# A change to a kernel

A Trainium2 kernel in raw Bass. Each change is traced through the code before it is run; then its result is given, and at the end why.

## The inputs

From the reference program:

~~~python
kernel_name = 'mk_adaln_d2_jaxref_r8_e24b9f'
~~~

The reference program's inputs, by name, type and shape:

~~~text
L0_attn_x: float32 [4, 1024, 128]
L0_attn_W_dq: float32 [32, 128]
L0_attn_W_uq: float32 [128, 32]
L0_attn_W_dkv: float32 [32, 128]
L0_attn_W_uk: float32 [128, 32]
L0_attn_W_uv: float32 [128, 32]
L0_attn_W_o: float32 [128, 128]
L0_ffn_weight: float32 [128, 128]
L0_ffn_bias: float32 [128]
L0_c: float32 [4, 128]
L0_wmod: float32 [128, 768]
L1_attn_wq: float32 [128, 128]
L1_attn_wk: float32 [128, 128]
L1_attn_wv: float32 [128, 128]
L1_attn_wo: float32 [128, 128]
L1_ffn_gamma: float32 [128]
L1_ffn_beta: float32 [128]
L1_ffn_w_q: float32 [2048, 128]
L1_ffn_keys: float32 [8, 32, 2, 128]
L1_ffn_key_in: float32 [1024, 128]
L1_ffn_key_out: float32 [1024, 128]
L1_c: float32 [4, 128]
L1_wmod: float32 [128, 768]
~~~

## The kernel

This version passes the check below. Parts that the changes do not touch are left out, as marked.

~~~python
from contextlib import ExitStack
import numpy as np
import concourse.bass as bass
from concourse import mybir
F32 = mybir.dt.float32
BF16 = mybir.dt.bfloat16
F16 = mybir.dt.float16
U32 = mybir.dt.uint32
U16 = mybir.dt.uint16
ALU = mybir.AluOpType
ACT = mybir.ActivationFunctionType
AX = mybir.AxisListType
P = 128
B, T, C = 4, 1024, 128
TOK = B * T
NT = TOK // P
TB = T // P
CH = 512
NCH = TOK // CH
NH, DH = 16, 8
# ... lines 21 to 32 left out
EB = 16
EA = NE // EB
# ... lines 35 to 41 left out
def setup(nc, ctx, d, k):
    def sb(name, shape, dt=F32):
        return ctx.enter_context(nc.sbuf_tensor(name, shape, dt))
# ... lines 45 to 51 left out
    k.key_in_t = sb("key_in_t", [P, EB, EA])
    k.key_out = sb("key_out", [P, EB, C])
# ... lines 54 to 66 left out
    def sb(name, shape, dt=F32):
        return ctx.enter_context(nc.sbuf_tensor(name, shape, dt))
# ... lines 69 to 81 left out
def weights(nc, d, k):
    with ExitStack() as ctx:
        def sb(name, shape, dt=F32):
            return ctx.enter_context(nc.sbuf_tensor(name, shape, dt))
        def sem(name):
            return ctx.enter_context(nc.semaphore(name))
# ... lines 88 to 100 left out
        kin = sb("kin", [EA, EB, C])
# ... lines 102 to 121 left out
        with nc.Block() as block:
# ... lines 123 to 145 left out
            def _(act):
# ... lines 147 to 153 left out
                act.dma_start(kin[:, :, :], d["L1_ffn_key_in"].rearrange("(a b) c -> a b c", b=EB)).then_inc(loaded, 16)
                for half in range(2):
                    act.dma_start(k.key_out[half * EA:(half + 1) * EA, :, :],
                                  d["L1_ffn_key_out"].rearrange("(a b) c -> a b c", b=EB)).then_inc(loaded, 16)
# ... lines 158 to 162 left out
                nc.scalar.activation(sil[:, 0, :], pb[0][:, 0:2 * B], ACT.Exp, scale=-1.0).then_inc(e_neg, 1)
# ... lines 164 to 175 left out
            def _(pe):
# ... lines 177 to 190 left out
                for b in range(EB):
# ... lines 192 to 204 left out
                for layer in range(2):
                    for j in range(6):
                        at = (6 * layer + j) * B
                        last = nc.tensor.matmul(pb[0][:, at:at + B], wmod[:, layer, j * C:(j + 1) * C],
# ... lines 209 to 221 left out
            def _(dve):
# ... lines 223 to 231 left out
                for j, w in enumerate((k.w_q1, k.w_k1)):
# ... lines 233 to 235 left out
                    nc.vector.tensor_scalar(turn[:, :, 0], src[:, :, 1], -1.0, None, ALU.mult)
# ... lines 237 to 254 left out
                nc.vector.tensor_tensor(sil[:, 3, :], pb[0][:, 0:2 * B], sil[:, 2, :], ALU.mult).then_inc(taken, 1)
# ... lines 256 to 266 left out
                for j in (0, 3):
                    g = rows[:, :, j, :]
                    nc.vector.tensor_scalar(gsign[:, j // 3, :, :], g, 0.0, 2.0, ALU.is_ge, ALU.mult)
                    link(nc.vector.scalar_tensor_tensor(out=gabs[:, j // 3, :, :], in0=g, scalar=-1.0, in1=g,
                                                        op0=ALU.mult, op1=ALU.max))
                link(nc.vector.tensor_scalar(gabs[:, :, :, :], gabs[:, :, :, :], 0.25, None, ALU.max))
                nc.vector.tensor_scalar(rows[:, :, 2, :], rows[:, :, 2, :], 1.0, None, ALU.add)
                for j in (0, 3):
                    ins = nc.vector.scalar_tensor_tensor(out=rows[:, :, j, :], in0=gsign[:, j // 3, :, :], scalar=-1.0,
                                                         in1=gabs[:, j // 3, :, :], op0=ALU.add, op1=ALU.mult)
# ... lines 277 to 279 left out
def norm_stats(nc, dve, k, link, b, var_ready):
    at = slice(b * TB, (b + 1) * TB)
# ... lines 282 to 284 left out
    mean = [k.stats[:, at, 1], k.stats[:, at, 4]]
    m2 = [k.stats[:, at, 2], k.stats[:, at, 5]]
    total, diff, dev, square = (k.tmp[:, i, at] for i in range(4))
# ... lines 288 to 290 left out
    nc.vector.tensor_scalar(k.mean[:, at], total, 0.5, None, ALU.mult)
    nc.vector.tensor_tensor(square, diff, diff, ALU.mult)
    link(nc.vector.tensor_scalar(dev, dev, 1.0 / C, EPS, ALU.mult, ALU.add))
    nc.vector.scalar_tensor_tensor(out=total, in0=square, scalar=0.25, in1=dev,
                                   op0=ALU.mult, op1=ALU.add).then_inc(var_ready, 1)
def norm_root(nc, pool, k, var_ready, rstd_ready, batches=range(B)):
    for b in batches:
        at = slice(b * TB, (b + 1) * TB)
        pool.wait_ge(var_ready, b + 1)
        nc.gpsimd.tensor_tensor(k.rstd[:, at], k.tmp[:, 0, at], k.half[:, at], ALU.pow).then_inc(rstd_ready, 1)
# ... lines 301 to 307 left out
        self.engine, self.sem, self.count = engine, sem, 0
# ... lines 309 to 312 left out
def normalise(nc, dve, k, out, tile, rows=CH // P):
    for j in range(rows):
        last = nc.vector.tensor_scalar(out[:, j, :], k.X[:, bass.ds(tile + j, 1), :].rearrange("p a c -> p (a c)"),
                                       k.mean[:, bass.ds(tile + j, 1)], k.rstd[:, bass.ds(tile + j, 1)],
                                       ALU.subtract, ALU.mult)
# ... lines 318 to 322 left out
def load_operands(sp, k, batch, g):
    at = bass.ds(batch * T, T)
    chans = slice(g * QH * DH, (g + 1) * QH * DH)
    for op, scratch in ((k.qop, k.qs), (k.kop, k.ks)):
        for i in range(PARTS):
            for j in range(PARTS):
                r = PARTS * DH * i + DH * j
                sp.dma_start(op[g][r:r + DH, :, :], scratch[i if op is k.qop else j, chans, at]
                             .rearrange("(h d) t -> d h t", d=DH)).then_inc(k.loaded[g], 16)
def project(nc, d, k, layer):
    with ExitStack() as ctx:
        def sb(name, shape, dt=F32):
            return ctx.enter_context(nc.sbuf_tensor(f"{name}_{layer}", shape, dt))
        def sem(name):
            return ctx.enter_context(nc.semaphore(f"{name}_{layer}"))
# ... lines 338 to 363 left out
        with nc.Block() as block:
            @block.sync
            def _(sp):
                if rope:
                    sp.dma_start(trig[:, :, :], d["trig"]).then_inc(trig_in, 16)
                for it in range(NCH // 2):
# ... lines 370 to 376 left out
                    if it == NCH // 2 - 2:
                        sp.wait_ge(op_clear, NG)
                        load_operands(sp, k, 0, 0)
                for u in range(2):
                    for w in range(2):
                        sp.wait_ge(stored[u][w], 16 * (NCH // 2))
            @block.vector
            def _(dve):
# ... lines 385 to 394 left out
                def pair(it, first, last):
                    for u in range(2):
# ... lines 397 to 401 left out
                        if rope:
                            for w in range(2):
# ... lines 404 to 406 left out
                                nc.vector.tensor_tensor(turn[w][:, 0, :], bank_q[w],
                                                        trig[:, 0, u * CH:(u + 1) * CH], ALU.mult)
                                nc.vector.tensor_tensor(turn[w][:, 1, :], bank_r[w],
                                                        trig[:, 1, u * CH:(u + 1) * CH], ALU.mult).then_inc(dve_free, 1)
# ... lines 411 to 422 left out
                each(dve, NCH // 2, pair)
            @block.tensor
            def _(pe):
# ... lines 426 to 453 left out
                each(pe, NCH // 2, pair)
            @block.scalar
            def _(act):
                def modulate(it, u, free):
# ... lines 458 to 461 left out
                    nc.scalar.activation(ht[u % 2][:, :], k.bank[u % 2], ACT.Identity,
                                         bias=k.mod_c[:, layer, 0, bass.ds(it + u // 2, 1)],
                                         scale=k.mod_c[:, layer, 1, bass.ds(it + u // 2, 1)]).then_inc(h_ready, 1)
                def pair(it, first, last):
                    for u in range(2):
                        if not (last and u == 1):
                            modulate(it, u + 1, first and u == 0)
                        for w in range(2):
# ... lines 470 to 474 left out
                            nc.scalar.activation(parts[u][w][:, 0, :], turn[w][:, 2, :] if rope else bank_q[w],
                                                 ACT.Copy).then_inc(hi_ready, 1)
                        act.wait_ge(proj_done, 6 * it + (3 * u + 3))
                        nc.scalar.activation(k.V[:, bass.ds((2 * it + u) * (CH // P), CH // P), :],
                                             bank_v.rearrange("p (n c) -> p n c", c=C), ACT.Copy).then_inc(act_free, 1)
                        for w in range(2):
                            act.wait_ge(rest_ready, 4 * it + (2 * u + w + 1))
                            nc.scalar.activation(parts[u][w][:, 1, :], rest[u][w][:, :], ACT.Copy).then_inc(mid_ready, 1)
                modulate(0, 0, True)
                each(act, NCH // 2, pair)
            @block.gpsimd
            def _(pool):
# ... lines 487 to 501 left out
                each(pool, NCH // 2, pair)
# ... lines 503 to 527 left out
def attention(nc, k, layer):
    with ExitStack() as ctx:
        def sb(name, shape, dt=F32):
            return ctx.enter_context(nc.sbuf_tensor(f"{name}_{layer}", shape, dt))
        def sem(name):
            return ctx.enter_context(nc.semaphore(f"{name}_{layer}"))
# ... lines 534 to 567 left out
        with nc.Block() as block:
# ... lines 569 to 589 left out
            def _(pool):
# ... lines 591 to 613 left out
                def add_output(it, g, job):
# ... lines 615 to 621 left out
                    nc.gpsimd.tensor_tensor(y, y, bcast(gate, 1, TB), ALU.mult).then_inc(gated, 1)
# ... lines 623 to 645 left out
            def _(dve):
                def maxima(quad, job, bank0, first, between=None):
                    for n, (h, heads, t, k0, w) in enumerate(PIECES):
                        if between and n == EARLY:
                            between()
                        at = ring_job(n) if between else n
                        dst = (neg_max[:, h:h + heads, t] if t < HALF
                               else neg_two[:, k0 // CH, h:h + heads, t - HALF])
                        dve.wait_ge(ring_full, job + (at + 1))
                        nc.vector.tensor_reduce(dst, ring[(bank0 + at) % RING][:, 0:heads * w]
                                                .rearrange("p (h k) -> p h k", h=heads), AX.X, ALU.max,
                                                negate=True).then_inc(ring_read, 1)
                    dve.wait_ge(ring_read, job + (at + 1))
# ... lines 659 to 670 left out
                    dve.wait_ge(ring_full, job + (at + 2))
                    if not first:
                        dve.wait_ge(max_in, 16 * quad)
                    nc.vector.tensor_copy(max_t[:, :], ring[(bank0 + at + 1) % RING][0:MAXROWS, 0:P // 2]
                                          .bitcast(BF16)).then_inc(ring_read, 1)
                def divide(job, bank0, tile, g, count):
                    for m in range(2):
# ... lines 678 to 682 left out
                        nc.vector.tensor_tensor(dst.rearrange("p n (h c) -> p n h c", c=DH), view[:, :, :, 0:DH],
                                                bcast(recip[:, m, :, :], 3, DH), ALU.mult).then_inc(ring_read, 1)
# ... lines 685 to 701 left out
            def _(act):
                act.sem_inc(exped, 2)
                act.sem_inc(out_ready, 1)
                def exp(it, g, n):
# ... lines 706 to 711 left out
                    nc.scalar.activation(probs[:, n % PBUF, lo:T], score[n % 2][:, lo:T], ACT.Exp,
                                         scale=float(DH) ** -0.5).then_inc(exped, 1)
                for n in range(LEAD):
                    exp(0, 0, n)
                def batch(it, last):
                    for g in range(NG):
# ... lines 718 to 725 left out
                        nc.scalar.activation(out_sb[:, :], k.psum[:, 2 * T:3 * T], ACT.Copy).then_inc(out_ready, 1)
# ... lines 727 to 730 left out
            def _(pe):
                def form(g, piece, job, bank, first):
                    h, heads, t, k0, w = piece
# ... lines 734 to 750 left out
                def turn_out(it, g, job, bank, m):
                    pe.wait_ge(out_ready, QB * it + (g + 1))
                    pe.wait_ge(ring_read, job - 1)
                    for n in range(TB // 2):
                        at = (m * (TB // 2) + n) * P
                        last = nc.tensor.transpose(ring[bank][:, n * P:(n + 1) * P], out_sb[:, at:at + P],
# ... lines 757 to 790 left out
                def form_next(it, g, pieces, between=lambda: None):
                    job, bank0 = job0(it, g)
                    for i, piece in enumerate(pieces):
                        if piece == 0:
                            pe.wait_ge(loaded[(g + 1) % NG], LOADS * it + LOADS * (1 + (g + 1) // NG))
                        if piece == EARLY:
                            turn_outs(it, g, job, bank0, EARLY)
                        at = ring_job(piece)
                        form((g + 1) % NG, PIECES[piece], job + at, (bank0 + at) % RING, False)
# ... lines 800 to 821 left out
                for n, piece in enumerate(PIECES):
                    form(0, piece, n, n % RING, n < RING)
# ... lines 824 to 845 left out
def block_linear(nc, k):
    BLK = 32
    NB = C // BLK
# ... lines 849 to 853 left out
    with ExitStack() as ctx:
        def sb(name, shape, dt=F32):
            return ctx.enter_context(nc.sbuf_tensor(name, shape, dt))
        def sem(name):
            return ctx.enter_context(nc.semaphore(name))
# ... lines 859 to 868 left out
        scale = sb("l_scale", [P, TB, NB])
# ... lines 870 to 887 left out
        with nc.Block() as block:
            @block.vector
            def _(dve):
                link = Chain(dve, chain)
                norm_stats(nc, dve, k, link, 0, var_ready)
                def quantise(src, dst, n, meanwhile=lambda: None):
# ... lines 894 to 898 left out
                    link(nc.vector.tensor_scalar(flat(scale), flat(amax), 1.0 / FP6_MAX, TINY, ALU.mult, ALU.max))
                    link(nc.vector.reciprocal(flat(inv), flat(scale)))
                    v, p, e, o, r, ro = (t[:, 0:n, :] for t in (val, power, even, odd, rnd, rnd_odd))
                    quantise.done += 1
                    link(nc.vector.tensor_tensor(blocks(v), blocks(src), bcast(flat(inv), 2, BLK), ALU.mult))
                    link(nc.vector.tensor_scalar(p.bitcast(U32), v.bitcast(U32), EXPONENT, None, ALU.bitwise_and))
                    nc.vector.tensor_scalar(o, p, 1.0, ODD, ALU.max, ALU.mult).then_inc(odd_ready, 1)
                    link(nc.vector.tensor_scalar(e, p, 1.0, MAGIC, ALU.max, ALU.mult))
# ... lines 907 to 911 left out
                    nc.vector.tensor_tensor(blocks(dst), blocks(r), bcast(flat(scale), 2, BLK),
                                            ALU.mult).then_inc(xd_ready, 1)
# ... lines 914 to 936 left out
            def _(pool):
                def modulate(b):
                    pool.wait_ge(h_ready, b + 1)
                    t = h[b % 2][:, :, :]
                    nc.gpsimd.tensor_tensor(t, t, bcast(k.mod_t[:, 0, b, 2, :], 1, TB), ALU.mult).then_inc(hm_ready, 1)
# ... lines 942 to 949 left out
                def update(b):
# ... lines 951 to 953 left out
                    nc.gpsimd.tensor_tensor(t, t, bcast(k.mod_t[:, 0, b, 3, :], 1, TB), ALU.mult).then_inc(added, 1)
# ... lines 955 to 968 left out
            def _(act):
                for n in range(B + 1):
                    act.wait_ge(turned, n + 1)
                    if n == 0:
                        nc.scalar.activation(wd_t[:, :], turn[:, 0:C], ACT.Copy).then_inc(xt_ready, 1)
                    else:
                        nc.scalar.activation(xd_t[:, :], turn, ACT.Copy).then_inc(xt_ready, 1)
# ... lines 976 to 992 left out
def project_out(nc, k):
    with ExitStack() as ctx:
        def sb(name, shape, dt=F32):
            return ctx.enter_context(nc.sbuf_tensor(name, shape, dt))
        def sem(name):
            return ctx.enter_context(nc.semaphore(name))
# ... lines 999 to 1004 left out
        with nc.Block() as block:
            @block.tensor
            def _(pe):
# ... lines 1008 to 1015 left out
                for c in range(NCH):
# ... lines 1017 to 1024 left out
                project_chunk(NCH - 1)
            @block.scalar
            def _(act):
                for c in range(NCH):
# ... lines 1029 to 1031 left out
                    nc.scalar.activation(yt[c % 2][:, :], turn[c % 2], ACT.Copy).then_inc(yt_ready, 1)
            @block.vector
            def _(dve):
                for c in range(NCH):
# ... lines 1036 to 1038 left out
                    nc.vector.tensor_tensor(gated[c % 2][:, :, :], out[c % 2].rearrange("p (n c) -> p n c", c=C),
                                            bcast(k.mod_t[:, 1, c * CH // T, 0, :], 1, R),
                                            ALU.mult).then_inc(gated_ready, 1)
            @block.gpsimd
            def _(pool):
                for c in range(NCH):
# ... lines 1045 to 1053 left out
def expert_input(nc, k, h3_t, affine):
    with ExitStack() as ctx:
        def sb(name, shape, dt=F32):
            return ctx.enter_context(nc.sbuf_tensor(name, shape, dt))
        def sem(name):
            return ctx.enter_context(nc.semaphore(name))
        xn = [sb(f"e_xn{u}", [P, CH // P, C]) for u in range(2)]
        bn = sb("e_bn", [P, NCH, 6])
# ... lines 1062 to 1068 left out
        with nc.Block() as block:
            @block.vector
            def _(dve):
# ... lines 1072 to 1079 left out
                def pair(it, first, last):
                    for u in range(2):
# ... lines 1082 to 1084 left out
                                dve.wait_ge(rstd_ready, it + 2)
                            normalise(nc, dve, k, xn[u], (2 * it + (u + 2)) * (CH // P)).then_inc(xn_ready, 1)
                        dve.wait_ge(h_ready, 2 * it + (u + 1))
                        dve.sem_inc(held, 1)
                        at = nc.vector.bn_stats(bn[:, bass.ds(2 * it + u, 1), :].rearrange("p a s -> p (a s)"),
                                                h3_t[:, bass.ds((2 * it + u) * CH, CH)])
                    return at
                link(each(dve, NCH // 2, pair))
                link(nc.vector.bn_aggr(mv[:, :], bn[:, :, :]))
                nc.vector.tensor_scalar(work[:, 0:1], mv[:, 1:2], EPS, None, ALU.add).then_inc(bn_var, 1)
                dve.wait_ge(bn_root, 1)
                link(nc.vector.tensor_tensor(affine[:, 0:1], work[:, 1:2], k.bn_w[:, 0:1], ALU.mult))
                link(nc.vector.tensor_tensor(work[:, 2:3], mv[:, 0:1], affine[:, 0:1], ALU.mult))
                nc.vector.tensor_tensor(affine[:, 1:2], k.bn_w[:, 1:2], work[:, 2:3], ALU.subtract)
            @block.gpsimd
            def _(pool):
                norm_root(nc, pool, k, var_ready, rstd_ready)
                pool.wait_ge(bn_var, 1)
                nc.gpsimd.tensor_tensor(work[:, 1:2], work[:, 0:1], k.half[:, 0:1], ALU.pow).then_inc(bn_root, 1)
            @block.tensor
            def _(pe):
                def pair(it, first, last):
                    for u in range(2):
                        pe.wait_ge(xn_ready, 2 * it + (u + 1))
                        if not first:
                            pe.wait_ge(h_ready, 2 * it + (u - 1))
                        for j in range(CH // P):
                            ins = nc.tensor.transpose(k.bank[u][:, j * P:(j + 1) * P], xn[u][:, j, :], k.ident[:, :])
                        ins.then_inc(xt_ready, 1)
                each(pe, NCH // 2, pair)
            @block.scalar
            def _(act):
                def pair(it, first, last):
                    for u in range(2):
                        act.wait_ge(xt_ready, 2 * it + (u + 1))
                        act.sem_inc(held, 1)
                        nc.scalar.activation(h3_t[:, bass.ds((2 * it + u) * CH, CH)], k.bank[u], ACT.Identity,
                                             bias=k.mod_c[:, 1, 3, bass.ds(it, 1)],
                                             scale=k.mod_c[:, 1, 4, bass.ds(it, 1)]).then_inc(h_ready, 1)
                each(act, NCH // 2, pair)
PAIRS = [(0, 1, 8), (1, 2, 4), (2, 4, 2), (4, 8, 1)]
CAND = sum((i1 - i0) * n for i0, i1, n in PAIRS)
def experts(nc, d, k, h3_t, affine):
    R = CH // P
    LIST = R * HS
    ROWS = HS * TOPK
    PICKS = LIST * TOPK
    HALF_TOK = CH // 2
    BANKS = 8
    SLOTS = HALF_TOK // BANKS
    PIECES_M = 4
    SPLIT = EA - 12
    SCALE = 1024.0
    ROUND = 1.5 * 2 ** 23 * EB
    X_BANK, E_BANK, P_BANK, Y_BANK = 0, 3, 4, 6
    RING_BANKS = (1, 2, 5)
    with ExitStack() as ctx:
        def sb(name, shape, dt=F32):
            return ctx.enter_context(nc.sbuf_tensor(name, shape, dt))
        def sem(name):
            return ctx.enter_context(nc.semaphore(name))
        xb = sb("x_xb", [P, CH])
        sim = sb("x_sim", [P, R, 2, HS, NK])
        top = sb("x_top", [P, 2, LIST, TOPK])
        ids = sb("x_ids", [P, 2, LIST, TOPK], U16)
        cand = sb("x_cand", [P, LIST, CAND])
        ecand = sb("x_ecand", [P, CAND, LIST], F16)
        best = sb("x_best", [P, LIST, TOPK])
        pick = sb("x_pick", [P, R, TOPK, HS], U16)
        hit = sb("x_hit", [P, CAND, PICKS], F16)
        diff = sb("x_diff", [P, LIST, TOPK])
        expd = sb("x_expd", [P, LIST, TOPK])
        total = sb("x_total", [P, 3, LIST])
        prob = sb("x_prob", [P, R, ROWS])
        prob16 = sb("x_prob16", [P, R, 2, ROWS], F16)
        bias = sb("x_bias", [P, EA - SPLIT + 1])
        e16 = sb("x_e16", [P, CH], F16)
        p16 = sb("x_p16", [P, CH], F16)
        rounded = sb("x_rounded", [P, CH])
        a16 = sb("x_a16", [P, CH], F16)
# ... lines 1165 to 1171 stand in the diff
        bias_ready = sem("x_bias_ready")
        xb_ready = sem("x_xb_ready")
        sim_made = sem("x_sim_made")
        sim_in = sem("x_sim_in")
        sim_used = sem("x_sim_used")
        diff_ready = sem("x_diff_ready")
        exp_ready = sem("x_exp_ready")
        hit_ready = sem("x_hit_ready")
        prob_ready = sem("x_prob_ready")
        e_made = sem("x_e_made")
        e_in = sem("x_e_in")
        p_made = sem("x_p_made")
        p_in = sem("x_p_in")
        a_ready = sem("x_a_ready")
        rows_ready = sem("x_rows_ready")
# ... lines 1187 to 1193 stand in the diff
        x_ready = sem("x_x_ready")
        stored = sem("x_stored")
        def ring_bank(use):
            return k.bank[RING_BANKS[use % len(RING_BANKS)]]
        def first_sum(w):
            return BANKS + 2 * BANKS * w
        def first_dot(w):
            return 2 * BANKS * w
        with nc.Block() as block:
            @block.sync
            def _(sp):
                out = d["out"].rearrange("b (n p) c -> p (b n) c", p=P)
                for w in range(NCH):
                    sp.wait_ge(x_ready, w + 1)
                    sp.dma_start(out[:, w * R:(w + 1) * R, :], k.X[:, w * R:(w + 1) * R, :]).then_inc(stored, 16)
                sp.wait_ge(stored, 16 * NCH)
            @block.gpsimd
            def _(pool):
                for w in range(NCH):
                    pool.wait_ge(yg_ready, w + 1)
                    x = k.X[:, w * R:(w + 1) * R, :]
                    nc.gpsimd.tensor_tensor(x, x, yg[:, :, :], ALU.add).then_inc(x_ready, 1)
            @block.scalar
            def _(act):
                def similar(w):
                    nc.scalar.activation(xb[:, :], h3_t[:, w * CH:(w + 1) * CH], ACT.Identity, bias=affine[:, 1:2],
                                         scale=affine[:, 0:1]).then_inc(xb_ready, 1)
                    if w:
                        act.wait_ge(sim_used, w)
                    for n in range(R):
                        act.wait_ge(sim_made, R * w + (n + 1))
                        nc.scalar.activation(sim[:, n, :, :, :],
                                             k.bank[X_BANK].rearrange("p (s h k) -> p s h k", s=2, h=HS),
                                             ACT.Copy).then_inc(sim_in, 1)
                def exp(w):
                    act.wait_ge(diff_ready, w + 1)
                    nc.scalar.activation(expd[:, :, :], diff[:, :, :], ACT.Exp).then_inc(exp_ready, 1)
                def columns(w):
                    act.wait_ge(e_made, w + 1)
                    if w:
                        act.wait_ge(a_ready, w)
                    nc.scalar.activation(e16[:, :], k.bank[E_BANK], ACT.Copy).then_inc(e_in, 1)
                    act.wait_ge(p_made, w + 1)
# ... lines 1237 to 1259 stand in the diff
                                                   bias=bias[:, a - SPLIT:a - SPLIT + 1])
                    return ins
                def rows(w, first, last, far):
                    act.wait_ge(far_ready, far)
                    mine = hot_a[:, first:last, :]
                    return nc.scalar.activation(mine, mine, ACT.Relu, bias=bias[:, EA - SPLIT:EA - SPLIT + 1],
                                                scale=-1.0)
# ... lines 1267 to 1272 stand in the diff
                            gelu(w, m)
                    distances(MID, EA).then_inc(far_ready, 1)
                    rows(w, SPLIT, MID, 2 * w + 1)
                    if w:
                        for m in range(BANKS // 2, BANKS):
                            gelu(w, m)
                    rows(w, MID, EA, 2 * w + 2).then_inc(rows_ready, 1)
                similar(0)
                for m in range(BANKS):
                    gelu(0, m)
                similar(1)
                exp(0)
                columns(0)
                similar(2)
                act.wait_ge(bias_ready, 1)
                hot_and_gelu(0)
# ... lines 1289 to 1299 stand in the diff
            @block.vector
            def _(dve):
                link = Chain(dve, chain)
                def by_pick(t):
                    return t.rearrange("p (n h) t -> p n t h", n=R)
                def find_top(w, tiles):
                    for n in tiles:
                        dve.wait_ge(sim_in, R * w + (n + 1))
                        for side in range(2):
                            for h in range(HS):
                                ins = nc.vector.max(out=top[:, side, n * HS + h, :], in_=sim[:, n, side, h, :])
                    link(ins)
                    for n in tiles:
                        for side in range(2):
                            for h in range(HS):
                                l = n * HS + h
                                ins = nc.vector.max_index(out=ids[:, side, l, :], in_max=top[:, side, l, :],
                                                          in_values=sim[:, n, side, h, :])
                    return ins
                def choose(w):
                    at = 0
                    for i0, i1, wide in PAIRS:
                        dst = cand[:, :, at:at + (i1 - i0) * wide].rearrange("p l (i j) -> p l i j", j=wide)
                        ins = nc.vector.tensor_tensor(dst, bcast(top[:, 0, :, i0:i1], 3, wide),
                                                      bcast(top[:, 1, :, 0:wide], 2, i1 - i0), ALU.add)
                        at += (i1 - i0) * wide
                    link(ins)
                    for l in range(LIST):
                        ins = nc.vector.max(out=best[:, l, :], in_=cand[:, l, :])
                    link(ins)
                    nc.vector.tensor_tensor(diff[:, :, :], best[:, :, :], best[:, :, 0:1].broadcast_to([P, LIST, TOPK]),
                                            ALU.subtract).then_inc(diff_ready, 1)
                    for n in range(R):
                        for h in range(HS):
                            l = n * HS + h
                            ins = nc.vector.max_index(out=pick[:, n, :, h], in_max=best[:, l, :], in_values=cand[:, l, :])
                    at = 0
                    for i0, i1, wide in PAIRS:
                        for i in range(i0, i1 if wide > 1 else i0 + 1):
                            if wide > 1:
                                x = bcast(ids[:, 0, :, i], 1, wide)
                                y = ids[:, 1, :, 0:wide].rearrange("p l j -> p j l")
                                n = wide
                            else:
                                x = ids[:, 0, :, i0:i1].rearrange("p l i -> p i l")
                                y = bcast(ids[:, 1, :, 0], 1, i1 - i0)
                                n = i1 - i0
                            nc.vector.scalar_tensor_tensor(out=ecand[:, at:at + n, :], in0=x, scalar=float(NK), in1=y,
                                                           op0=ALU.mult, op1=ALU.add)
                            at += n
                    link(ins)
                    for c in range(CAND):
                        ins = nc.vector.tensor_scalar(hit[:, c, :], pick[:, :, :, :].rearrange("p n t h -> p (n t h)"),
                                                      float(c), None, ALU.is_equal)
                    link(ins)
                    ranks = hit[:, :, :].rearrange("p c (n t h) -> p (c n) t h", n=R, t=TOPK)
                    nc.vector.tensor_tensor(ranks, ranks,
                                            bcast(ecand[:, :, :].rearrange("p c (n h) -> p (c n) h", n=R), 2, TOPK),
                                            ALU.mult).then_inc(hit_ready, 1)
                    dve.wait_ge(exp_ready, w + 1)
                    link(nc.vector.tensor_reduce(total[:, 0, :], expd[:, :, :], AX.X, ALU.add))
                    link(nc.vector.tensor_scalar(total[:, 1, :], total[:, 0, :], 1.0 / SCALE, None, ALU.mult))
                    link(nc.vector.reciprocal(total[:, 2, :], total[:, 1, :]))
                    link(nc.vector.tensor_tensor(prob[:, :, :].rearrange("p n (t h) -> p n t h", t=TOPK),
                                                 by_pick(expd[:, :, :]),
                                                 bcast(total[:, 2, :].rearrange("p (n h) -> p n h", n=R), 2, TOPK),
                                                 ALU.mult))
                    link(nc.vector.tensor_copy(prob16[:, :, 0, :], prob[:, :, :]))
# ... lines 1368 to 1376 stand in the diff
                        dve.wait_ge(x_ready, w)
                    y = k.psum[:, Y_BANK * CH:(Y_BANK + 2) * CH].rearrange("p (j x) -> p j x", j=2)[:, :, 0:2 * C]
                    nc.vector.tensor_tensor(yg[:, :, :].rearrange("p (j n) c -> p j n c", j=2),
                                            y.rearrange("p j (n c) -> p j n c", c=C),
                                            bcast(bcast(k.gate[:, w * CH // T, :], 1, 2), 1, 2),
                                            ALU.mult).then_inc(yg_ready, 1)
                def split_ids(w):
                    dve.wait_ge(e_in, w + 1)
                    link(nc.vector.tensor_scalar(rounded[:, :], e16[:, :], 0.5 - EB / 2, ROUND, ALU.add, ALU.add))
                    if w:
                        dve.wait_ge(rows_ready, w)
                    link(nc.vector.tensor_scalar(a16[:, :], rounded[:, :], -ROUND, None, ALU.add))
                    nc.vector.tensor_tensor(b16[:, :], e16[:, :], a16[:, :], ALU.subtract).then_inc(a_ready, 1)
                def make_hot(w):
                    dve.wait_ge(a_ready, w + 1)
                    for b in range(EB):
                        ins = nc.vector.tensor_scalar(wts[:, b, :], b16[:, :], float(b), None, ALU.is_equal)
                    link(ins)
                    for a in range(SPLIT):
                        nc.vector.tensor_scalar(hot_a[:, a, :], a16[:, :], float(EB * a), None, ALU.is_equal)
                    dve.wait_ge(p_in, w + 1)
                    nc.vector.tensor_tensor(wts[:, :, :], wts[:, :, :], bcast(p16[:, :], 1, EB),
                                            ALU.mult).then_inc(hot_ready, 1)
                for a in range(SPLIT, EA):
                    nc.vector.memset(bias[:, a - SPLIT:a - SPLIT + 1], -float(EB * a))
                nc.vector.memset(bias[:, EA - SPLIT:EA - SPLIT + 1], 1.0).then_inc(bias_ready, 1)
                find_top(0, range(R)).then_inc(sim_used, 1)
                choose(0)
                find_top(1, range(R)).then_inc(sim_used, 1)
                split_ids(0)
                make_hot(0)
                for w in range(NCH):
                    if w + 1 < NCH:
# ... lines 1410 to 1417 stand in the diff
                    gate_piece(w, 1)
                    if w + 2 < NCH:
                        find_top(w + 2, range(R // 2, R)).then_inc(sim_used, 1)
                    if w + 1 < NCH:
                        split_ids(w + 1)
                    gate_piece(w, 2)
                    gate_piece(w, 3)
                    if w + 1 < NCH:
                        make_hot(w + 1)
                gate_output(NCH - 1)
            @block.tensor
            def _(pe):
                def similar(w):
                    pe.wait_ge(xb_ready, w + 1)
                    for n in range(R):
                        if w or n:
                            pe.wait_ge(sim_in, R * w + n)
                        nc.tensor.matmul(k.bank[X_BANK], xb[:, n * P:(n + 1) * P], k.w_sim[:, :],
                                         start=True, stop=True).then_inc(sim_made, 1)
                def turn_picks(w):
                    pe.wait_ge(hit_ready, w + 1)
                    if w:
                        pe.wait_ge(e_in, w)
                    for n in range(R):
                        for c in range(CAND):
                            for copy in range(2):
                                ins = nc.tensor.matmul(k.bank[E_BANK][copy * ROWS:(copy + 1) * ROWS, n * P:(n + 1) * P],
                                                       hit[:, c, n * ROWS:(n + 1) * ROWS], k.identh[:, :],
                                                       start=(c == 0), stop=(c == CAND - 1))
                    ins.then_inc(e_made, 1)
                    pe.wait_ge(prob_ready, w + 1)
                    if w:
                        pe.wait_ge(p_in, w)
                    for n in range(R):
                        ins = nc.tensor.matmul(k.bank[P_BANK][:, n * P:(n + 1) * P],
                                               prob16[:, n, :, :].rearrange("p u r -> p (u r)"), k.identh[:, :],
                                               start=True, stop=True)
                    ins.then_inc(p_made, 1)
# ... lines 1456 to 1462 stand in the diff
                                ins = nc.tensor.matmul(ring_bank(use)[j * EA:(j + 1) * EA, s * EB:(s + 1) * EB],
                                                       hot_a[:, :, col], wts[:, :, col], start=True, stop=True)
                        ins.then_inc(ring_made, 1)
# ... lines 1466 to 1473 stand in the diff
                                ins = nc.tensor.matmul(ring_bank(use)[j * EA:(j + 1) * EA,
                                                                      i * HALF_TOK:(i + 1) * HALF_TOK],
                                                       k.key_in_t[:, 2 * m + i, :], h3_t[:, at:at + HALF_TOK],
# ... lines 1477 to 1483 stand in the diff
                        for b in range(EB):
                            for j in range(2):
                                half = slice(j * EA, (j + 1) * EA)
                                ins = nc.tensor.matmul(k.bank[Y_BANK + j][:, n * C:(n + 1) * C],
                                                       gel[half, b, n * P:(n + 1) * P], k.key_out[half, b, :],
                                                       start=(b == 0), stop=(b == EB - 1))
                    ins.then_inc(y_made, 1)
                similar(0)
                dots(0)
                similar(1)
                turn_picks(0)
                similar(2)
                for w in range(NCH):
                    pe.wait_ge(hot_ready, w + 1)
                    pe.wait_ge(rows_ready, w + 1)
                    sums(w, range(0, BANKS // 2))
                    if w + 1 < NCH:
                        turn_picks(w + 1)
                    sums(w, range(BANKS // 2, BANKS))
                    output(w)
                    if w + 1 < NCH:
                        dots(w + 1)
                    if w + 3 < NCH:
                        similar(w + 3)
def program(nc, d):
    with ExitStack() as ctx:
        k = Layout()
        setup(nc, ctx, d, k)
        with ExitStack() as attention_ctx:
            setup_attention(nc, attention_ctx, k)
            weights(nc, d, k)
            with ExitStack() as operands:
                setup_operands(nc, operands, k, 0)
                project(nc, d, k, 0)
                attention(nc, k, 0)
            block_linear(nc, k)
            with ExitStack() as operands:
                setup_operands(nc, operands, k, 1)
                project(nc, d, k, 1)
                attention(nc, k, 1)
            project_out(nc, k)
        h3_t = ctx.enter_context(nc.sbuf_tensor("h3_t", [P, TOK], F32))
        affine = ctx.enter_context(nc.sbuf_tensor("affine", [P, 2], F32))
        expert_input(nc, k, h3_t, affine)
        experts(nc, d, k, h3_t, affine)
def kernel(**inputs):
    import concourse.bacc as bacc
    from concourse.bass_utils import run_bass_kernel_spmd
    nc = bacc.Bacc("TRN2", target_bir_lowering=False, num_devices=1)
    arrays = {name: np.ascontiguousarray(array) for name, array in inputs.items()}
    arrays["trig"] = trig_table()
    d = {name: nc.dram_tensor(name, array.shape, mybir.dt.from_np(array.dtype), kind="ExternalInput").ap()
         for name, array in arrays.items()}
    d["out"] = nc.dram_tensor("out", (B, T, C), F32, kind="ExternalOutput").ap()
    program(nc, d)
    return run_bass_kernel_spmd(nc, [arrays], core_ids=[0]).results[0]["out"]
~~~

## The check

Each version is built for the chip and then run in the instruction-level simulator with its race detector on. The run must end, and the outputs must be finite and agree with the reference within bounds. A version can fail by a data race, a semaphore race, a deadlock, NaN or inf, wrong values, a read of memory that it has not written, or a refusal by the build. The simulator fills memory that was never written with NaN and refuses most reads of bytes that still belong to an earlier tile. The race detector takes semaphore waits and drains, with what follows from them, as order. Queue order serves between TensorE's matmuls and transposes, except in the row-tile case below; on another engine it does not order a compute instruction's write after an earlier compute instruction's read, whatever the distance. It also counts as data races, when nothing orders them, two engines on one PSUM bank and 32-partition quadrant, reads included; two matmuls from different row tiles of one tiling mode into one bank and quadrant; and two Pool instructions in which different Q7 cores both read or both write the same 16 partitions, the cores being counted from each operand's start partition. A wait on an engine's compute instruction covers its earlier compute instructions. Most reads of SBUF or PSUM bytes last written under another tensor's name are refused, padding included.

## Change 1, to the kernel above

~~~diff
--- before.py
+++ after.py
@@ -1165,7 +1165,6 @@
         b16 = sb("x_b16", [P, CH], F16)
         hot_a = sb("x_hot_a", [P, EA, CH], F16)
         wts = sb("x_wts", [P, EB, CH], F16)
-        S = [sb(f"x_S{u}", [P, EB, 2 * SLOTS]) for u in range(2)]
         gel = sb("x_gel", [P, EB, HALF_TOK])
         yg = sb("x_yg", [P, R, C])
         chain = sem("x_chain")
@@ -1187,7 +1186,7 @@
         far_ready = sem("x_far_ready")
         hot_ready = sem("x_hot_ready")
         ring_made = sem("x_ring_made")
-        ring_in = sem("x_ring_in")
+        dot_in = sem("x_dot_in")
         g_made = sem("x_g_made")
         y_made = sem("x_y_made")
         yg_ready = sem("x_yg_ready")
@@ -1237,23 +1236,12 @@
                     if w:
                         act.wait_ge(hot_ready, w)
                     nc.scalar.activation(p16[:, :], k.bank[P_BANK], ACT.Copy).then_inc(p_in, 1)
-                def take_sums(w, banks):
-                    for m in banks:
-                        use = first_sum(w) + m
-                        act.wait_ge(ring_made, use + 1)
-                        piece = PIECES_M * w + m // 2
-                        if m % 2 == 0 and piece >= 2:
-                            act.wait_ge(g_made, piece - 1)
-                        at = (m % 2) * SLOTS
-                        nc.scalar.activation(S[(m // 2) % 2][:, :, at:at + SLOTS],
-                                             ring_bank(use).rearrange("p (s b) -> p b s", b=EB),
-                                             ACT.Copy, scale=1.0 / SCALE).then_inc(ring_in, 1)
                 def gelu(w, m):
                     use = first_dot(w) + m
                     act.wait_ge(ring_made, use + 1)
                     nc.scalar.activation(gel[:, 2 * m:2 * m + 2, :],
                                          ring_bank(use).rearrange("p (b t) -> p b t", b=2),
-                                         ACT.Gelu).then_inc(ring_in, 1)
+                                         ACT.Gelu).then_inc(dot_in, 1)
                 def distances(first, last):
                     for a in range(first, last):
                         ins = nc.scalar.activation(hot_a[:, a, :], a16[:, :], ACT.Abs,
@@ -1267,6 +1255,8 @@
                 def hot_and_gelu(w):
                     MID = (SPLIT + EA) // 2
                     act.wait_ge(a_ready, w + 1)
+                    if w:
+                        act.wait_ge(ring_made, first_sum(w - 1) + BANKS)
                     distances(SPLIT, MID).then_inc(far_ready, 1)
                     if w:
                         for m in range(BANKS // 2):
@@ -1289,11 +1279,8 @@
                 for w in range(NCH):
                     if w + 1 < NCH:
                         exp(w + 1)
-                    take_sums(w, range(0, BANKS // 2))
                     if w + 1 < NCH:
                         columns(w + 1)
-                    take_sums(w, range(BANKS // 2, BANKS))
-                    if w + 1 < NCH:
                         hot_and_gelu(w + 1)
                     if w + 3 < NCH:
                         similar(w + 3)
@@ -1368,9 +1355,13 @@
                     nc.vector.tensor_tensor(prob16[:, :, 1, :], prob[:, :, :], prob16[:, :, 0, :],
                                             ALU.subtract).then_inc(prob_ready, 1)
                 def gate_piece(w, q):
-                    dve.wait_ge(ring_in, first_sum(w) + 2 * q + 2)
-                    at = gel[:, :, 2 * q * SLOTS:(2 * q + 2) * SLOTS]
-                    nc.vector.tensor_tensor(at, at, S[q % 2][:, :, :], ALU.mult).then_inc(g_made, 1)
+                    for m in (2 * q, 2 * q + 1):
+                        use = first_sum(w) + m
+                        dve.wait_ge(ring_made, use + 1)
+                        at = gel[:, :, m * SLOTS:(m + 1) * SLOTS]
+                        nc.vector.scalar_tensor_tensor(out=at, in0=ring_bank(use).rearrange("p (s b) -> p b s", b=EB),
+                                                       scalar=1.0 / SCALE, in1=at, op0=ALU.mult,
+                                                       op1=ALU.mult).then_inc(g_made, 1)
                 def gate_output(w):
                     dve.wait_ge(y_made, w + 1)
                     if w:
@@ -1410,8 +1401,7 @@
                         choose(w + 1)
                     if w:
                         gate_output(w - 1)
-                    if w == 0:
-                        dve.wait_ge(ring_in, BANKS)
+                    dve.wait_ge(dot_in, BANKS * (w + 1))
                     gate_piece(w, 0)
                     if w + 2 < NCH:
                         find_top(w + 2, range(0, R // 2))
@@ -1456,7 +1446,10 @@
                 def sums(w, banks):
                     for m in banks:
                         use = first_sum(w) + m
-                        pe.wait_ge(ring_in, use - (len(RING_BANKS) - 1))
+                        if m < len(RING_BANKS):
+                            pe.wait_ge(dot_in, BANKS * w + BANKS - len(RING_BANKS) + m + 1)
+                        else:
+                            pe.wait_ge(g_made, BANKS * w + m - len(RING_BANKS) + 1)
                         for s in range(SLOTS):
                             for j in range(2):
                                 col = j * HALF_TOK + m * SLOTS + s
@@ -1466,8 +1459,10 @@
                 def dots(w):
                     for m in range(BANKS):
                         use = first_dot(w) + m
-                        if use >= len(RING_BANKS):
-                            pe.wait_ge(ring_in, use - (len(RING_BANKS) - 1))
+                        if m >= len(RING_BANKS):
+                            pe.wait_ge(dot_in, BANKS * w + m - len(RING_BANKS) + 1)
+                        elif w:
+                            pe.wait_ge(g_made, BANKS * w - len(RING_BANKS) + m + 1)
                         for i in range(2):
                             for j in range(2):
                                 at = w * CH + j * HALF_TOK
@@ -1477,7 +1472,7 @@
                                                        start=True, stop=True)
                         ins.then_inc(ring_made, 1)
                 def output(w):
-                    pe.wait_ge(g_made, PIECES_M * (w + 1))
+                    pe.wait_ge(g_made, BANKS * (w + 1))
                     if w:
                         pe.wait_ge(yg_ready, w)
                     for n in range(R // 2):
~~~

### Trace

1. Diff in order.
 - `S`: two [P, EB, 2*SLOTS] SBUF buffers go.
 - `ring_in` becomes `dot_in`.
 - `take_sums` (ACT copying sums from ring banks into `S`) goes; `gelu` now increments `dot_in`.
 - `hot_and_gelu`: for w>0, a wait on `ring_made`.
 - ACT loop: both `take_sums` calls go, with their waits on `ring_made` and `g_made`.
 - `gate_piece`: two DVE instructions per piece read ring banks directly; `g_made` now counts 8 per window.
 - DVE loop: `dot_in` wait on every trip.
 - PE `sums`, `dots`, `output`: waits rewritten to `dot_in` and `g_made`.

2. Shapes and operands. EB is 16; SLOTS = 256/8 = 32. A ring bank holds 512 fp32 = 32*16, so `rearrange("p (s b) -> p b s", b=EB)` gives [128,16,32]. `gel[:, :, m * SLOTS:(m + 1) * SLOTS]` is [128,16,32] as well; m=7 ends at 256. The Trainium skill's page on PSUM allows a VectorE instruction one tensor input from PSUM; here `in0` is PSUM and `in1` is SBUF, output fp32 in SBUF. `out` and `in1` are the same pattern, element on element. The arithmetic is (sum * 1/1024) * gel, as ACT's scaled copy and then the multiply gave. Values stay.

3. Leftover names. `S`, `take_sums` and `ring_in` have their uses in the diffed regions, and each is removed or renamed. `PIECES_M` stays defined and unused.

4. Ring reuse, with use = 16w+m for dots and 16w+8+m for sums, over three banks. Each use must wait for the consumer of use-3.
 - sums, m=0..2: use-3 = 16w+5+m is dot 5+m of window w, count 8w+6+m. The code has `BANKS * w + BANKS - len(RING_BANKS) + m + 1` = 8w+6+m. For w=0: 6, 7, 8.
 - sums, m=3..7: the consumer is gate m-3, count 8w+m-2. The code gives 8w+m-3+1, the same: 1..5 for w=0, 57..61 for w=7.
 - dots, m=0..2, w>0: use-3 is sum 5+m of window w-1, count 8(w-1)+6+m = 8w-2+m. The code: `BANKS * w - len(RING_BANKS) + m + 1`, equal. For w=1: 6, 7, 8.
 - dots, m=3..7: the consumer is gelu m-3, count 8w+m-2; the code agrees. For w=0, m=0..2 nothing came before in this block.
 Both increments sit on the reading instruction, so a PE write cannot meet a DVE or ACT read in one bank.

5. Could ACT and DVE read one bank at once? A bank passes from gelu to DVE only after a PE write that waited for `dot_in`, and back only after a PE write that waited for `g_made`; each reader also waits for `ring_made` of its own use. The banks 1, 2, 5 are apart from 0, 3, 4, 6, 7.

6. Is `gel` finished before DVE multiplies it? A gate touches all 16 values of b, so all eight gelus are needed. `dve.wait_ge(dot_in, BANKS * (w + 1))` supplies them: 8 on the first trip, 64 on the last. In the other direction, gelu(w+1) overwrites `gel` after `ring_made` of dots(w+1). The PE queue puts output(w) ahead of these, and a PE wait covers earlier ones. output(w) itself waits for `g_made` 8(w+1), all eight gates.

7. Waits that left with `take_sums`: ACT used them to know that sums(w-1) had read `hot_a` before `distances` rewrites rows SPLIT..EA. Now `act.wait_ge(ring_made, first_sum(w - 1) + BANKS)` = 8+16(w-1)+8 = 16w, exactly the last sum of window w-1. For w=1 that is 16. It stands before the first `distances`. Window 0 has no earlier reader.

8. DVE used to learn of PE progress through ACT. make_hot(w+1) overwrites `wts` and `hot_a[:, a, :]` for a<SPLIT. It follows gate_piece(w,3), whose m=7 waits for `ring_made` 16w+16, all sums of w. split_ids(w+1) rewrites `a16`; DVE's own reads of it in make_hot(w) precede `hot_ready`, PE waits for `hot_ready` before sums(w), and gate_piece(w,0) waits for `ring_made` of those. ACT's reads are covered by `rows_ready`. `hit` and `prob16`, rewritten in choose(w+1), are covered by `p_in` in make_hot(w), after `p_made`.

9. ACT moves: columns(w+1) now follows exp(w+1) at once. `e16` is held by `a_ready` and `p16` by `hot_ready`; the banks by `e_made` and `p_made`. Neither guard lay in the removed function.

10. Deadlock, trip w=0. DVE choose(1) needs ACT exp(1), first in ACT's loop. DVE then waits for `dot_in` 8, given before the loop. PE does sums 0..2; m=3 needs `g_made` 1 from gate 0. Gates 0..3 can finish. PE turn_picks(1) gets `hit_ready` and `prob_ready` from choose(1); ACT columns(1) follows, with `hot_ready` 1 already there. DVE split_ids(1) gets `e_in` 2 and `rows_ready` 1. PE sums 4..6 need `g_made` 2..4, and m=7 needs 5, from gate_piece(0,2), which comes after split_ids(1) and does not await ACT's hot_and_gelu(1). `ring_made` reaches 16, ACT proceeds; gate 7 lets output(0) and dots(1) run, whose m=3 needs `dot_in` 9, given by gelu(1,0).

11. A middle trip, w=3: find_top(5) needs `sim_in` from similar(5), issued at the end of trip 2. gate_output(2) sits before gate_piece(3,0), so output(3) finds `yg_ready` 3. In trip 3, `dot_in` 32 comes from hot_and_gelu(3) in ACT's trip 2, after dots(3) in PE's trip 2. On the last trip, w=7, ACT does nothing more; sums and gates run between PE and DVE alone and gate_output(7) ends it.

12. Semaphore races: `dot_in` is raised by ACT alone, `g_made` by DVE alone and `ring_made` by PE alone, each in its engine's order. Nothing clears them. No wait can be met by another engine's increment.

13. Weighing: no fault found. The riskiest new access is DVE's direct read of a ring bank that PE will rewrite three uses later; it is closed by `pe.wait_ge(g_made, BANKS * w + m - len(RING_BANKS) + 1)` and its counterpart in `dots`. The second, the `hot_a` rewrite, is closed by the new `ring_made` wait. SBUF use shrinks. The forecast is a pass.

Verdict before the run: it passes the check (chance of passing: 93 in 100).

### Result

The version passed the check. It also gave the right result on a Trainium2 chip.

## Why change 1 passed

A near version failed with a data race:

~~~text
RaceCondition: Single-core race (core 0)
WRITE(x_hot_a) without proper synchronization with prior op READ(x_hot_a) which is PE instruction #6966, but this WRITE is only synchronized with PE instructions through #6965.
Prior Instruction I-18170 :  PE Matmult wait:S[x_g_made]>=2 out=[dt.float32@psum_set+512:[[4096, 64], [1, 16]]] in=[dt.float16@x_wts_set+128:[[8192, 128], [512, 16]], dt.float16@x_hot_a_set+128:[[32768, 128], [512, 64]]] start_tensor_calc=True stop_tensor_calc=True tile_size=(128, 64) tile_position=(0, 0) 
[cut]
~~~

From that version to this one:

~~~diff
--- before.py
+++ after.py
@@ -1256,4 +1256,6 @@
                     MID = (SPLIT + EA) // 2
                     act.wait_ge(a_ready, w + 1)
+                    if w:
+                        act.wait_ge(ring_made, first_sum(w - 1) + BANKS)
                     distances(SPLIT, MID).then_inc(far_ready, 1)
                     if w:
~~~

The easiest place to break it was the ACT loop. Its removed `take_sums(w, range(BANKS // 2, BANKS))` waited on `ring_made` up to `first_sum(w) + BANKS`. That wait also told ACT that PE had finished reading `hot_a` in `sums(w)`, before `distances` rewrote rows `SPLIT..EA` for the next window. `columns` waits on `p_made`, which follows `turn_picks(w + 1)`, so it covers only the first four sums. The new `act.wait_ge(ring_made, first_sum(w - 1) + BANKS)` restores the order: 16 for w=1, the last sum of window 0.

The near version lacks exactly these two lines. Its message names the PE read: `wait:S[x_g_made]>=2`, column 128, PSUM offset 512. That is m=4 of `sums(0)`: 128/32 = 4, 4-3+1 = 2, use 12 in bank 1, the first matmul after `turn_picks(1)`. The write was ordered only through #6965, likely the last matmul of `turn_picks(1)`. The writer is cut from the message; it is likely ACT's `distances(SPLIT, MID)` in `hot_and_gelu(1)`.

The deciding rule is the checker's, seen in the message: a write must be ordered by a semaphore after another engine's earlier read. The Trainium skill's architecture page likewise says engines synchronise only through semaphores.

The trace in hindsight. The forecast was right. Step 7 decided it: it listed the order lost with `take_sums` and closed it with the new wait, 8+16(w-1)+8 = 16w. The near version's race confirms that this line carries the order. Recounted, the ring thresholds of step 4 hold (sums 6, 7, 8 and 1..5 for w=0, 57..61 for w=7; dots 6, 7, 8 for w=1), as do 8 and 64 in step 6 and 32 in step 11. Step 3's claim that no use of `S` or `ring_in` remains can be checked in full, since both names are local to `experts` and every line of `experts` is printed or stands in the diff; the successful build agrees. The pass and the correct chip run also leave no deadlock or wrong value on the runs made.

To carry over. When a consumer moves from one engine to another, list every buffer that the old consumer's waits also protected on its engine. Here the removed ACT reads of PSUM had also ordered ACT's rewrite of `hot_a` after the PE matmuls.
